# A change to a kernel

A Trainium2 kernel in raw Bass. Each change is traced through the code before it is run; then its result is given, and at the end why.

## The inputs

The reference program's inputs, by name, type and shape:

~~~text
x: float32 [8, 256, 256]
ctx_2048: float32 [8, 1601, 256]
g_xattn: float32 [2]
g_ffn: float32 [2]
L0_xattn_Wq: float32 [256, 256]
L0_xattn_bq: float32 [256]
L0_xattn_Wkv: float32 [256, 512]
L0_xattn_bkv: float32 [512]
L0_xattn_Wp: float32 [256, 256]
L0_xattn_bp: float32 [256]
L0_ffn_W_r: float32 [8, 256]
L0_ffn_b_r: float32 [8]
L0_ffn_W1: float32 [1024, 256]
L0_ffn_b1: float32 [1024]
L0_ffn_W2: float32 [256, 1024]
L0_ffn_b2: float32 [256]
L0_ffn_A1: float32 [8, 8, 256]
L0_ffn_B1: float32 [8, 1024, 8]
L0_ffn_A2: float32 [8, 8, 1024]
L0_ffn_B2: float32 [8, 256, 8]
L1_xattn_wq: float32 [256, 256]
L1_xattn_bq: float32 [256]
L1_xattn_wkv: float32 [512, 256]
L1_xattn_bkv: float32 [512]
L1_xattn_wp: float32 [256, 256]
L1_xattn_bp: float32 [256]
L1_ffn_gate_w: float32 [1024, 256]
L1_ffn_gate_b: float32 [1024]
L1_ffn_val_w: float32 [1024, 256]
L1_ffn_val_b: float32 [1024]
L1_ffn_out_w: float32 [256, 1024]
L1_ffn_out_b: float32 [256]
~~~

## The kernel

This version passes the check below. Parts that the changes do not touch are left out, as marked.

~~~python
from contextlib import ExitStack
import math
import concourse.bass as bass
from concourse import mybir
F32 = mybir.dt.float32
F16 = mybir.dt.float16
BF16 = mybir.dt.bfloat16
ALU = mybir.AluOpType
ACT = mybir.ActivationFunctionType
AX = mybir.AxisListType
RMAX = bass.bass_isa.ReduceOp.max
P = 128
BANK = 512
HEADS = 16
HD = 16
D = HEADS * HD
EXPERTS, RANK = 8, 8
ER = EXPERTS * RANK
# ... lines 19 to 21 left out
KEY_PARTS = (0, 1, 2, 0, 1, 0)
QUERY_PARTS = (0, 0, 0, 1, 1, 2)
ROWS = 6 * HD
MROWS = 3
# ... lines 26 to 30 left out
M_AT, IROWS = 2 * HD, 6
E_ROWS = 3 * HD + IROWS
M_ROWS = slice(64, 64 + 3 * HD)
class Shapes:
    def __init__(self, x_shape, ctx_shape):
        self.B, self.LQ, _ = x_shape
        self.LK = ctx_shape[1]
        self.T = self.B * self.LQ
        self.NT = self.T // P
        self.NK = self.B * self.LK
        self.QC = 1024
        self.QT = self.QC // P
# ... lines 43 to 45 left out
        self.NE = self.KTILES
        self.KLAST = self.NK - (self.KTILES - 1) * self.KT
        assert 0 < self.KLAST <= self.KT and self.KTILES % 2 == 0
        self.SLOTS = 3
        count = -(-self.NK // BANK)
        count += -count % self.SLOTS
        wide = 2 * -(-self.NK // (2 * count))
        self.PIECES = [(at, min(wide, self.NK - at), i % self.SLOTS) for i, at in enumerate(range(0, self.NK, wide))]
        assert len(self.PIECES) == count and wide <= BANK
        self.MC = len(self.PIECES)
        self.NM = self.QT * self.MC
# ... lines 57 to 65 stand in the diff
def on_all_rows(vector):
    return vector.rearrange("(a n) -> a n", a=1).broadcast_to([P, vector.shape[0]])
class Kernel:
    def __init__(self, nc, sh, w, out):
        self.nc, self.sh, self.w, self.out = nc, sh, w, out
        self.count = {}
    def link(self, eng, ins, sem):
        self.count[id(sem)] = self.count.get(id(sem), 0) + 1
        ins.then_inc(sem, 1)
        eng.wait_ge(sem, self.count[id(sem)])
    def sb(self, ctx, name, shape, dt=F32):
        return ctx.enter_context(self.nc.sbuf_tensor(name, shape, dt))
    def sem(self, ctx, name):
        return self.sems.enter_context(self.nc.semaphore(name))
    def build(self):
        nc, sh = self.nc, self.sh
        with ExitStack() as self.sems, ExitStack() as ctx:
            self.PS = ctx.enter_context(nc.psum_tensor("PS", [P, 8, BANK], F32))
            self.x = self.sb(ctx, "x", [P, sh.NT, D])
            self.idf = self.sb(ctx, "idf", [P, P])
            self.idb = self.sb(ctx, "idb", [P, P], BF16)
# ... lines 87 to 100 left out
            self.d_k0 = dram("d_k0", [4, HEADS + 1, HD, sh.NK], BF16)
            self.d_inv = dram("d_inv", [HEADS + 1, IROWS, sh.NK], BF16)
            self.d_sk = dram("d_sk", [P, HEADS + 1, sh.KTILES], F32)
            self.d_v0 = dram("d_v0", [HEADS + 1, P, sh.VQ * P], F16)
# ... lines 105 to 111 stand in the diff
            self.d_sv = dram("d_sv", [D], F32)
            self.setup()
            self.first_queries()
            self.first_keys()
# ... lines 116 to 124 left out
    def setup(self):
        nc, sh, w = self.nc, self.sh, self.w
        with ExitStack() as ctx:
# ... lines 128 to 132 left out
            def _(sp):
                sp.dma_start(self.x[:, :, :], w["x"].rearrange("b (t p) d -> p (b t) d", p=P)).then_inc(ld, 16)
                sp.dma_start(raw[:, 0:2], on_all_rows(w["g_xattn"])).then_inc(ld, 16)
                sp.dma_start(raw[:, 2:4], on_all_rows(w["g_ffn"])).then_inc(ld, 16)
                sp.wait_ge(ld, 48)
            @block.gpsimd
            def _(g):
                g.memset(self.idf[:, :], 0.0).then_inc(zero_f, 1)
                g.memset(self.idb[:, :], 0.0).then_inc(zero_f, 1)
                g.memset(self.onesf[:, :], 1.0).then_inc(zero_f, 1)
                g.wait_ge(zero_f, 3)
                for m in (self.idf, self.idb):
# ... lines 145 to 148 left out
            def _(a):
                a.wait_ge(ld, 48)
                self.link(a, a.activation(self.gates[:, :], raw[:, :], ACT.Tanh), self.ac)
    def layernorm(self, ctx, tag, xn, extra_loads=None, keep=None):
        nc, sh = self.nc, self.sh
        NT = sh.NT
# ... lines 155 to 159 left out
        with nc.Block() as block:
            @block.sync
            def _(sp):
                if extra_loads:
                    extra_loads(sp)
            @block.vector
            def _(v):
                self.link(v, v.tensor_reduce(st[:, 0, :], self.x[:, :, :], AX.X, ALU.add), self.dv)
                self.link(v, v.tensor_scalar(st[:, 1, :], st[:, 0, :], 1.0 / D, None, ALU.mult), self.dv)
                v.tensor_tensor(xn[:, :, :], self.x[:, :, :], along(st[:, 1, :], 2, D),
                                ALU.subtract).then_inc(centred, 1)
# ... lines 171 to 178 left out
            def _(a):
                a.wait_ge(centred, now)
                a.activation(sq[:, :, :], xn[:, :, :], ACT.Square).then_inc(squared, 1)
                a.wait_ge(var_ready, now)
                self.link(a, a.activation(st[:, 3, :], st[:, 2, :], ACT.Sqrt), self.ac)
                a.sem_inc(std_ready, 1)
    def transpose_rows(self, tag, src, dst, dt, halves=2):
        nc, sh = self.nc, self.sh
# ... lines 187 to 190 left out
        with ExitStack() as ctx:
# ... lines 192 to 194 left out
            def bank(b):
                v = self.PS[:, b % 8, :]
                return v if dt == F32 else v.bitcast(BF16)[:, 0:BANK]
            @block.tensor
            def _(pe):
                for b in range(banks):
                    if b >= 8:
                        pe.wait_ge(taken, before + b - 7)
                    for i in range(per):
                        c, t = jobs[per * b + i]
                        last = pe.transpose(bank(b)[:, i * P:(i + 1) * P], src[:, t, c * P:(c + 1) * P], ident[:, :])
                    last.then_inc(full, 1)
            @block.vector
            def _(v):
                for b in range(banks):
                    c, t = jobs[per * b]
                    v.wait_ge(full, before + b + 1)
                    v.tensor_copy(dst[:, c, t * P:(t + per) * P], bank(b)).then_inc(taken, 1)
                v.wait_ge(taken, before + banks)
# ... lines 214 to 218 left out
    def to_tokens(self, tag, srcT, W, rows=D):
        nc, sh = self.nc, self.sh
        done = None
        with nc.Block() as block:
            @block.tensor
            def _(pe):
                for t in range(sh.NT):
                    for c in range(2):
                        ins = pe.matmul(self.PS[:, t // 2, (t % 2) * D:(t % 2 + 1) * D],
# ... lines 228 to 232 left out
    def first_queries(self):
        nc, sh, w = self.nc, self.sh, self.w
        NT = sh.NT
        G = NT * HEADS
        with ExitStack() as ctx:
            xn = self.sb(ctx, "xn0", [P, NT, D])
            xT = self.sb(ctx, "xT0", [P, 2, sh.T])
            W = self.sb(ctx, "wq0", [P, 2, D])
# ... lines 241 to 284 left out
    def first_keys(self):
        nc, sh, w = self.nc, self.sh, self.w
        KT, NKT = sh.KT, sh.KTILES
        self.vctx = ExitStack()
        self.v_raw = self.sb(self.vctx, "v_raw", [P, NKT, D])
        GT = 2
        NG = NKT // GT
        with ExitStack() as ctx:
            W = self.sb(ctx, "wkv", [P, 2, 2 * D])
# ... lines 294 to 317 left out
            def tiles(g):
                return [(j, min(KT, sh.NK - (g * GT + j) * KT)) for j in range(GT)]
# ... lines 320 to 394 left out
                def chained(ins):
                    nonlocal links
                    links += 1
                    ins.then_inc(ip_chain, 1)
                    g.wait_ge(ip_chain, links)
# ... lines 400 to 466 left out
        nc, sh = self.nc, self.sh
# ... lines 468 to 525 left out
            def _(g):
                g.memset(vq[:, :, :, :], 0.0).then_inc(zeroed, 1)
                g.memset(ones[:, :], 1.0).then_inc(zeroed, 1)
                g.wait_ge(part_max, 1)
                g.partition_all_reduce(amx[:, :], mx[:, :], P, RMAX).then_inc(all_max, 1)
# ... lines 531 to 567 left out
        nc, sh = self.nc, self.sh
        NE, NM, NC, KT, QC, QT, MC = sh.NE, sh.NM, sh.NC, sh.KT, sh.QC, sh.QT, sh.MC
        IB = 2 * NC
        LOOPS = HEADS // 2
        RE = 8
        LAG = 4
        AHEAD = 15
        TURN = NE - 4
# ... lines 576 to 579 left out
        K_DMAS, Q_DMAS, O_DMAS = 9, 6, 8
# ... lines 581 to 598 left out
            scores_e, exp_done = self.sem(ctx, "scores_e"), self.sem(ctx, "exp_done")
            rounded = self.sem(ctx, "rounded")
            av_done, scores_m, max_done = (self.sem(ctx, n) for n in ("av_done", "scores_m", "max_done"))
            m_split, m_turned, m_rows = (self.sem(ctx, n) for n in ("m_split", "m_turned", "m_rows"))
            gathered, o_stored = self.sem(ctx, "o_gathered"), [self.sem(ctx, f"o_stored{i}") for i in range(2)]
            chain = self.sem(ctx, "m_chain")
            sp_held, pool_held = self.sem(ctx, "sp_held"), self.sem(ctx, "pool_held")
            block = ctx.enter_context(nc.Block())
            LINKS = 6
            def e_bank(i, s):
                return 2 * ((i + s + (s > TURN)) % 2)
# ... lines 610 to 669 left out
            def load_v(sp, h, b, at):
                r = slice(at * P // V_DMAS, (at + 1) * P // V_DMAS)
                sp.dma_start(Vb[r, b, :, :].rearrange("p t d -> p (t d)"), self.d_v0[h, r, 0:sh.KTILES * 2 * HD]).then_inc(ld_v[b], 16)
# ... lines 673 to 834 left out
                def gather(n, b, o_used):
                    a.wait_ge(av_done, (n + 1) * NE)
                    if o_used is not None:
                        a.wait_ge(o_stored[b], o_used)
                    a.activation(og[:, b, :], self.PS[:, O_BANK, 0:QW], ACT.Copy).then_inc(gathered, 1)
                def rows(n, b, bank):
                    a.wait_ge(m_turned, n + 1)
                    a.activation(Qb[M_AT:M_AT + IROWS, b, :], self.PS[M_AT:M_AT + IROWS, bank, :].bitcast(BF16),
                                 ACT.Copy).then_inc(m_rows, 1)
# ... lines 844 to 875 left out
                def chained(ins, val):
                    ins.then_inc(chain, 1)
                    v.wait_ge(chain, val)
                def m_piece(n, j):
                    v.wait_ge(scores_m, n * NM + j + 1)
                    _, wd, slot = sh.PIECES[j % MC]
                    src = self.PS[:, M_BANK + slot, 0:wd]
                    v.tensor_reduce(mx[:, j:j + 1], src, AX.X, ALU.max).then_inc(max_done, 1)
# ... lines 884 to 915 left out
        nc, sh, w = self.nc, self.sh, self.w
        NT = sh.NT
# ... lines 918 to 974 left out
                    def _(v):
                        self.qdq_rows(v, ot, o[3][:, :, :].rearrange("p c t -> p (c t)").rearrange("p (t d) -> p t d", d=D),
                                      sx[:, 0, :], sx[:, 1, :], NT)
                        self.qdq_rows(v, W[:, :, :], ow[:, :, :], st2[:, 0:2], st2[:, 2:4], 2)
# ... lines 979 to 984 left out
                def _(v):
                    t = o[2][:, :, :].rearrange("p c t -> p (c t)").rearrange("p (t d) -> p t d", d=D)
                    self.link(v, v.tensor_tensor(t, self.tokens_psum(), along(bp[:, :], 1, NT), ALU.add), self.dv)
                    self.link(v, v.scalar_tensor_tensor(out=self.x[:, :, :], in0=t, scalar=self.gates[:, layer:layer + 1],
                                                        in1=self.x[:, :, :], op0=ALU.mult, op1=ALU.add), self.dv)
    def qdq_rows(self, v, src, dst, scale, recip, n):
        self.link(v, v.tensor_reduce(scale, src, AX.X, ALU.max, apply_absolute_value=True), self.dv)
# ... lines 992 to 1002 left out
            def _(pe):
                for c in range(2):
                    for t in range(2):
                        last = pe.transpose(self.PS[:, 0, (2 * c + t) * P:(2 * c + t + 1) * P], src[:, t, c * P:(c + 1) * P], self.idf[:, :])
                last.then_inc(full, 1)
            @block.vector
            def _(v):
                v.wait_ge(full, 1)
                self.link(v, v.tensor_copy(dst[:, :, :].rearrange("p c o -> p (c o)"), self.PS[:, 0, :]), self.dv)
    def transpose_back(self, srcT, dst):
        nc, sh = self.nc, self.sh
# ... lines 1014 to 1024 left out
            def _(v):
                v.wait_ge(full, 1)
                self.link(v, v.tensor_copy(dst, self.tokens_psum()), self.dv)
    def moe(self):
        nc, sh, w = self.nc, self.sh, self.w
        NT, F = sh.NT, w["L0_ffn_W1T"].shape[1]
# ... lines 1031 to 1088 left out
                def _(g):
                    for i in range(EXPERTS):
                        ins = g.memset(ranks[:, i:i + 1], float(EXPERTS - i))
                        ins.then_inc(ranked, 1)
                @block.scalar
                def _(a):
                    a.wait_ge(shifted, 1)
                    a.activation(pr[:, :, :], pr[:, :, :], ACT.Exp).then_inc(exped, 1)
# ... lines 1097 to 1133 left out
                    def _(pe):
                        for t in range(NT):
                            last = pe.transpose(self.PS[0:ER, 4 + t // 4, (t % 4) * P:(t % 4 + 1) * P], z1[:, t, :], self.idf[:, :])
                        last.then_inc(full, 1)
                    @block.vector
                    def _(v):
                        v.wait_ge(full, 1)
                        self.link(v, v.tensor_copy(z1T[:, k, :], self.PS[0:ER, 4:4 + NT // 4, :].rearrange("p b n -> p (b n)")), self.dv)
# ... lines 1142 to 1209 left out
    def second_queries(self):
        nc, sh, w = self.nc, self.sh, self.w
        NT = sh.NT
        with ExitStack() as ctx:
            xn = self.sb(ctx, "xn1", [P, NT, D])
            xT = self.sb(ctx, "xT1", [P, 2, sh.T])
            W = self.sb(ctx, "wq1", [P, 2, D])
# ... lines 1217 to 1231 left out
                def _(v):
                    self.qdq_rows(v, xn[:, :, :], tmp[:, :, :], st[:, 0, :], st[:, 1, :], NT)
                    self.qdq_rows(v, W[:, :, :], Wd[:, :, :], st2[:, 0:2], st2[:, 2:4], 2)
# ... lines 1235 to 1239 left out
                def _(v):
                    q = xn[:, :, :]
                    self.link(v, v.tensor_tensor(q, self.tokens_psum(), along(bq[:, :], 1, NT), ALU.add), self.dv)
                    self.link(v, v.tensor_scalar(q, q, 0.25, None, ALU.mult), self.dv)
                    self.split3(v, q, parts[:, 0], parts[:, 1], parts[:, 2], tmp[:, :, :])
            stored = self.sem(ctx, "q1_stored")
            for i in range(3):
                self.transpose_rows(f"_q1{i}", parts[:, i], pT, BF16)
                with nc.Block() as block:
                    @block.sync
                    def _(sp):
                        for c in range(2):
# ... lines 1252 to 1254 left out
                            sp.dma_start(self.d_q1[i, sh.B, 8 * c:8 * c + 8].rearrange("h d n -> (h d) n"),
                                         pT[:, c, 0:sh.LQ]).then_inc(stored, 16)
                        sp.wait_ge(stored, 32 * (sh.B + 1) * (i + 1))
    def second_keys(self):
        nc, sh, w = self.nc, self.sh, self.w
        LK, KT1 = sh.LK, sh.KT1
        cuts = [(x, min(BANK, LK - x)) for x in range(0, LK, BANK)]
        with ExitStack() as ctx:
            W = self.sb(ctx, "wkv1", [P, 2, 2 * D])
# ... lines 1264 to 1276 left out
            NB = sh.B
            KJ = 2 * len(cuts)
            @block.sync
            def _(sp):
# ... lines 1281 to 1288 left out
                def store(b):
                    sp.wait_ge(k_parts, b + 1)
                    sp.wait_ge(v_made, b + 1)
                    for bb in ([b, NB] if b == 0 else [b]):
# ... lines 1293 to 1296 left out
                        sp.dma_start(self.d_v1[bb], vv[:, :, :, :].rearrange("p t h d -> p (t h d)")).then_inc(kv_stored, 16)
# ... lines 1298 to 1304 left out
            def _(g):
                g.memset(vv[:, :, :, :], 1.0).then_inc(ones, 1)
            @block.tensor
            def _(pe):
                pe.wait_ge(ld_w, 48)
                for b in range(NB):
                    pe.wait_ge(ld_c[b % 2], 16 * (b // 2 + 1))
                    for m in range(2):
                        for x, (k0, wd) in enumerate(cuts):
# ... lines 1314 to 1316 left out
                            for c in range(2):
                                ins = pe.matmul(self.PS[:, j % 4, 0:wd], W[:, c, m * P:(m + 1) * P], cT[:, b % 2, c, k0:k0 + wd],
                                                start=(c == 0), stop=(c == 1))
                            ins.then_inc(k_ps, 1)
                    for t in range(KT1):
                        n = sh.K1LAST if t == KT1 - 1 else P
                        j = b * KT1 + t
                        if j >= 4:
                            pe.wait_ge(v_taken, j - 3)
                        for c in range(2):
                            ins = pe.matmul(self.PS[0:n, 4 + j % 4, 0:D], cT[:, b % 2, c, t * P:t * P + n], W[:, c, D:2 * D],
                                            start=(c == 0), stop=(c == 1))
                        ins.then_inc(v_ps, 1)
                    pe.wait_ge(v_ps, (b + 1) * KT1)
                    pe.sem_inc(read_c, 1)
            @block.scalar
            def _(a):
                a.wait_ge(ld_w, 48)
                for b in range(NB):
                    if b >= 1:
                        a.wait_ge(k_parts, b)
                    for m in range(2):
                        for x, (k0, wd) in enumerate(cuts):
                            j = b * KJ + m * len(cuts) + x
                            a.wait_ge(k_ps, j + 1)
                            a.activation(kf[:, m, k0:k0 + wd], self.PS[:, j % 4, 0:wd], ACT.Identity,
                                         bias=bk[:, m:m + 1]).then_inc(k_taken, 1)
            @block.vector
            def _(v):
                v.wait_ge(ones, 1)
                v.wait_ge(ld_w, 48)
                for b in range(NB):
                    if b >= 1:
                        v.wait_ge(kv_stored, 16 * 7 * (b + 1))
                    for t in range(KT1):
                        n = sh.K1LAST if t == KT1 - 1 else P
                        j = b * KT1 + t
# ... lines 1354 to 1356 left out
                    v.wait_ge(v_taken, (b + 1) * KT1)
                    v.sem_inc(v_made, 1)
                    v.wait_ge(k_taken, (b + 1) * KJ)
                    self.split3(v, kf[:, :, :], kp[:, 0], kp[:, 1], kp[:, 2], kt[:, :, :])
# ... lines 1361 to 1594 stand in the diff
        NF = F // P
        with ExitStack() as ctx:
            xn = self.sb(ctx, "xnf", [P, NT, D])
            st = self.sb(ctx, "fst", [P, 3, NT])
# ... lines 1599 to 1622 left out
            for i, name in enumerate(srcs):
                with ExitStack() as c2:
                    block = c2.enter_context(nc.Block())
                    @block.sync
                    def _(sp):
                        src = w[name]
                        cc = src.shape[0] // P
                        sp.dma_start(wf[:, :].rearrange("p (c n) -> p c n", c=cc), src.rearrange("(c p) n -> p c n", p=P)).then_inc(ld, 16)
                    @block.tensor
                    def _(pe):
                        pe.wait_ge(part, i + 1)
                        pe.matmul(self.PS[:, 0, 0:2], self.onesf[:, :], gw[:, i, 0:2], start=True, stop=True).then_inc(summed, 1)
                    @block.vector
                    def _(v):
# ... lines 1637 to 1640 left out
                        v.sem_inc(part, 1)
# ... lines 1642 to 1661 left out
            with ExitStack() as c2:
                gv_ps, g_taken, v_taken, g_ready, g_act = (self.sem(c2, n) for n in ("gv_ps", "g_taken", "v_taken", "g_ready", "g_act"))
                h_ready, h_turned, hT_ready, o_ps, o_taken = (self.sem(c2, n) for n in ("hq_ready", "hq_turned", "hqT_ready", "fo_ps", "fo_taken"))
                stored = self.sem(c2, "out_stored")
# ... lines 1666 to 1669 left out
                def _(pe):
                    def gv(t):
# ... lines 1672 to 1674 left out
                        for x, ww in ((0, tg), (2, tv)):
                            for f in range(2):
                                for c in range(2):
                                    ins = pe.matmul(self.PS[:, x + f, :], xT[:, c, t * P:(t + 1) * P], ww[:, c, f * BANK:(f + 1) * BANK],
                                                    start=(c == 0), stop=(c == 1))
                        ins.then_inc(gv_ps, 1)
                    def rest(t):
# ... lines 1682 to 1684 left out
                        for f in range(NF):
                            ins = pe.transpose(self.PS[:, 4, :].bitcast(BF16)[:, f * P:(f + 1) * P], hb[:, t % 2, f * P:(f + 1) * P], self.idb[:, :])
                        ins.then_inc(h_turned, 1)
# ... lines 1688 to 1690 left out
                        for f in range(NF):
                            ins = pe.matmul(self.PS[:, 5 + t % 2, 0:D], hT[:, t % 2, f * P:(f + 1) * P], to[:, f, :],
                                            start=(f == 0), stop=(f == NF - 1))
                        ins.then_inc(o_ps, 1)
# ... lines 1695 to 1750 left out
                def _(sp):
                    for t in range(NT):
                        sp.wait_ge(o_ready, t + 1)
                        sp.dma_start(out_v[:, t, :], self.x[:, t, :]).then_inc(stored, 16)
                    sp.wait_ge(stored, 16 * NT)
# ... lines 1756 to 1793 left out
~~~

## The check

Each version is built for the chip and then run in the instruction-level simulator with its race detector on. The run must end, and the outputs must be finite and agree with the reference within bounds. A version can fail by a data race, a semaphore race, a deadlock, NaN or inf, wrong values, a read of memory that it has not written, or a refusal by the build. The simulator fills memory that was never written with NaN and refuses most reads of bytes that still belong to an earlier tile. The race detector takes semaphore waits and drains, with what follows from them, as order. Queue order serves between TensorE's matmuls and transposes, except in the row-tile case below; on another engine it does not order a compute instruction's write after an earlier compute instruction's read, whatever the distance. It also counts as data races, when nothing orders them, two engines on one PSUM bank and 32-partition quadrant, reads included; two matmuls from different row tiles of one tiling mode into one bank and quadrant; and two Pool instructions in which different Q7 cores both read or both write the same 16 partitions, the cores being counted from each operand's start partition. A wait on an engine's compute instruction covers its earlier compute instructions. Most reads of SBUF or PSUM bytes last written under another tensor's name are refused, padding included.

## Change 1, to the kernel above

~~~diff
--- before.py
+++ after.py
@@ -57,9 +57,6 @@
         self.VQ = (self.KTILES + 3) // 4
         self.KT1 = (self.LK + P - 1) // P
         self.K1LAST = self.LK - (self.KT1 - 1) * P
-        self.NE1 = (self.KT1 + 3) // 4
-        self.MC1 = (self.LK + 1023) // 1024
-        self.NM1 = 2 * self.MC1
 def along(ap, axis, n):
     shape = list(ap.shape)
     return ap.unsqueeze(axis).broadcast_to(shape[:axis] + [n] + shape[axis:])
@@ -105,7 +102,7 @@
             self.d_q1 = dram("d_q1", [3, sh.B + 1, HEADS, HD, sh.LQ], BF16)
             self.d_k1 = dram("d_k1", [3, sh.B + 1, HEADS, HD, sh.LK], BF16)
             self.d_v1 = dram("d_v1", [sh.B + 1, P, sh.KT1 * HEADS * 2 * HD], F32)
-            self.o_parts = (1, 4)
+            self.o_parts = (1, 1)
             self.d_o = [dram(f"d_o{i}", [n, D, sh.T], F32) for i, n in enumerate(self.o_parts)]
             self.d_s = [dram(f"d_s{i}", [n, HEADS, sh.T], F32) for i, n in enumerate(self.o_parts)]
             self.d_r = [dram(f"d_r{i}", [HEADS, sh.T], F32) for i in range(2)]
@@ -1361,234 +1358,311 @@
                     v.sem_inc(k_parts, 1)
     def second_attention(self):
         nc, sh = self.nc, self.sh
-        LK, KT1, NE, NM, MC, LQ = sh.LK, sh.KT1, sh.NE1, sh.NM1, sh.MC1, sh.LQ
+        LK, KT1, LQ = sh.LK, sh.KT1, sh.LQ
         NB = sh.B
-        RE = 4
-        assert (HEADS * NE) % RE == 0 and (HEADS * NE) % 2 == 0
+        QH = 4
+        NE = KT1
+        SETS = 4
+        IB = 2 * HEADS // QH
+        LOOPS = NB // 2
+        RE = 8
+        LAG = 3
+        BATCH = 2
+        SLOTS = 3
+        AHEAD = 12
+        TURN = NE - 2
+        QT = LQ // P
+        NT = QH * QT
+        WHOLE = LK // BANK
+        LEFT = LK - WHOLE * BANK
+        KQ_DMAS, O_DMAS = 12, 8
+        assert (NE + 1) % 2 == 0 and (IB * NE) % RE == 0 and IB % SETS == 0 and QH * LQ == 2 * BANK
+        pieces, kept = [], []
+        for tq in range(NT):
+            pieces += [(((tq, c * BANK, BANK, 0),), tq * (WHOLE + 1) + c) for c in range(WHOLE)]
+            kept.append(tq)
+            if len(kept) == SLOTS or tq == NT - 1:
+                pieces.append((tuple((t, WHOLE * BANK, LEFT, i * LEFT) for i, t in enumerate(kept)), None))
+                kept = []
+        NM = len(pieces)
+        assert NM % SLOTS == 0 and SLOTS * LEFT <= BANK
+        stream = [(1, j) for j in range(AHEAD, NM)] + [(2, j) for j in range(AHEAD)]
+        order, owed, at = [], [], 0
+        for s in range(NE):
+            order.append(("e", s))
+            if s == TURN:
+                order.append(("turn",))
+            while at * NE < (s + 1) * NM:
+                order.append(("m", *stream[at]))
+                at += 1
+            if s < LAG:
+                owed.append(("av", -1, NE + s - LAG))
+            owed += [("av", 0, t) for t in range(NE) if max(t + LAG, LAG + 2 + t // 2) == s]
+            if len(owed) >= BATCH or s in (LAG - 1, NE - 1):
+                order += owed
+                owed = []
+        assert at == NM and order.index(("m", 1, NM - 1)) < order.index(("e", TURN - 3))
         with ExitStack() as ctx:
-            Kb = self.sb(ctx, "b_K", [ROWS + MROWS, 4, LK], BF16)
-            Qb = self.sb(ctx, "b_Q", [P, 4, LQ], BF16)
+            Kb = self.sb(ctx, "b_K", [ROWS + MROWS, SETS, QH, LK], BF16)
+            Qb = self.sb(ctx, "b_Q", [ROWS + MROWS, SETS, QH * LQ], BF16)
             Vb = self.sb(ctx, "b_V", [P, 2, KT1, HEADS, 2 * HD])
-            e = self.sb(ctx, "b_e", [P, RE, 4 * LQ])
-            mx = self.sb(ctx, "b_mx", [P, NM])
-            ms = self.sb(ctx, "b_ms", [P, 4, 2])
-            mparts = self.sb(ctx, "b_mparts", [P, 2, P], BF16)
+            e = self.sb(ctx, "b_e", [P, RE, 2 * BANK])
+            mx = self.sb(ctx, "b_mx", [P, NT * (WHOLE + 1)])
+            ms = self.sb(ctx, "b_ms", [P, 3, NT])
+            mparts = self.sb(ctx, "b_mparts", [P, NT, P], BF16)
             og = self.sb(ctx, "b_og", [P, 2, LQ])
             init = self.sem(ctx, "b_init")
-            ld_kq = [self.sem(ctx, f"kq1_loaded{b}") for b in range(4)]
+            ld_kq = [self.sem(ctx, f"kq1_loaded{b}") for b in range(SETS)]
             ld_v = [self.sem(ctx, f"v1_loaded{b}") for b in range(2)]
             scores_e, exp_done, av_done, scores_m, max_done = (self.sem(ctx, n) for n in (
                 "scores_e1", "exp_done1", "av_done1", "scores_m1", "max_done1"))
-            m_split, m_turned, m_rows = (self.sem(ctx, n) for n in ("m_split1", "m_turned1", "m_rows1"))
+            m_ready, m_split, m_turned, m_rows = (self.sem(ctx, n) for n in ("m_ready1", "m_split1", "m_turned1", "m_rows1"))
             gathered, o_stored = self.sem(ctx, "o_gathered1"), [self.sem(ctx, f"o1_stored{i}") for i in range(2)]
             chain = self.sem(ctx, "m_chain1")
-            sp_held = self.sem(ctx, "sp_held1")
+            sp_held, pool_held = self.sem(ctx, "sp_held1"), self.sem(ctx, "pool_held1")
             block = ctx.enter_context(nc.Block())
-            LINKS = 5
-            O_BANK, M_BANK = 4, 6
-            def bank(k):
-                return 2 * (k % 2)
-            def tiles(s):
-                return [(t, sh.K1LAST if t == KT1 - 1 else P) for t in range(4 * s, min(4 * s + 4, KT1))]
-            def mpieces(s):
-                return list(range(s * NM // NE, (s + 1) * NM // NE))
-            @block.gpsimd
-            def _(g):
-                g.memset(Kb[ROWS:ROWS + MROWS, :, :], 1.0).then_inc(init, 1)
-                g.wait_ge(init, 1)
-                g.memset(mparts[:, :, :], 0.0).then_inc(init, 1)
-            def load_kq(sp, b, h, slot):
+            LINKS = 4
+            O_BANK, M_BANK = 4, 5
+            T_BANK = 2 * ((TURN + 1) % 2)
+            def e_bank(s):
+                return 2 * ((s + (s > TURN)) % 2)
+            def rows_of(s):
+                return sh.K1LAST if s == KT1 - 1 else P
+            def load_kq(sp, b, quad, slot):
+                h = quad * QH
                 for r in range(6):
-                    sp.dma_start(Kb[r * HD:(r + 1) * HD, slot, :], self.d_k1[KEY_PARTS[r], b, h]).then_inc(ld_kq[slot], 16)
-                    sp.dma_start(Qb[r * HD:(r + 1) * HD, slot, :], self.d_q1[QUERY_PARTS[r], b, h]).then_inc(ld_kq[slot], 16)
-            def load_v(sp, b, slot):
-                sp.dma_start(Vb[:, slot, :, :, :].rearrange("p t h d -> p (t h d)"), self.d_v1[b]).then_inc(ld_v[slot], 16)
-            def store_o(sp, b, h):
-                for j in range(4):
-                    sp.dma_start(self.d_o[1][j][h * HD:(h + 1) * HD].rearrange("d (b t) -> b d t", t=LQ)[b],
-                                 og[32 * j:32 * j + HD, h % 2, :]).then_inc(o_stored[h % 2], 16)
-                    sp.dma_start(self.d_s[1][j][h:h + 1].rearrange("a (b t) -> b a t", t=LQ)[b],
-                                 og[32 * j + HD:32 * j + HD + 1, h % 2, :]).then_inc(o_stored[h % 2], 16)
-            IB = 2 * HEADS
-            LOOPS = NB // 2
+                    sp.dma_start(Qb[r * HD:(r + 1) * HD, slot, :].rearrange("p (h n) -> p h n", n=LQ),
+                                 self.d_q1[QUERY_PARTS[r], b, h:h + QH].rearrange("h d n -> d h n")).then_inc(ld_kq[slot], 16)
+                    sp.dma_start(Kb[r * HD:(r + 1) * HD, slot, :, :],
+                                 self.d_k1[KEY_PARTS[r], b, h:h + QH].rearrange("h d n -> d h n")).then_inc(ld_kq[slot], 16)
+            def load_v(sp, b, slot, quarter):
+                r = slice(quarter * P // 4, (quarter + 1) * P // 4)
+                sp.dma_start(Vb[r, slot, :, :, :].rearrange("p t h d -> p (t h d)"), self.d_v1[b, r]).then_inc(ld_v[slot], 16)
+            def store_o(sp, b, h, slot):
+                for j in range(QH):
+                    sp.dma_start(self.d_o[1][0][(h + j) * HD:(h + j + 1) * HD].rearrange("d (b t) -> b d t", t=LQ)[b],
+                                 og[32 * j:32 * j + HD, slot, :]).then_inc(o_stored[slot], 16)
+                    sp.dma_start(self.d_s[1][0][h + j:h + j + 1].rearrange("a (b t) -> b a t", t=LQ)[b],
+                                 og[32 * j + HD:32 * j + HD + 1, slot, :]).then_inc(o_stored[slot], 16)
             @block.sync
             def _(sp):
-                load_kq(sp, 0, 0, 0)
-                load_v(sp, 0, 0)
-                load_kq(sp, 0, 1, 1)
+                for quad in range(3):
+                    load_kq(sp, 0, quad, quad)
+                    if quad == 0:
+                        for quarter in range(4):
+                            load_v(sp, 0, 0, quarter)
+                def stored(g, i):
+                    sp.wait_ge(gathered, g * IB + i + 1)
+                    sp.sem_inc(sp_held, 1)
+                    store_o(sp, 2 * g + i // 4, i % 4 * QH, i % 2)
                 def body(g, i, first_body):
                     n = g * IB + i
-                    if not (first_body and i < 2):
-                        sp.wait_ge(scores_e, (n - 1) * NE)
+                    if not (first_body and i == 0):
+                        sp.wait_ge(scores_e, n * NE)
                         sp.sem_inc(sp_held, 1)
-                    bb, hh = divmod(i + 2, HEADS)
-                    if bb < 2:
-                        load_kq(sp, 2 * g + bb, hh, (i + 2) % 4)
-                    else:
-                        load_kq(sp, 2 * g + 2, hh, (i + 2) % 4)
-                    if i % HEADS == 0:
-                        if not (first_body and i == 0):
-                            sp.wait_ge(av_done, n * NE)
-                            sp.sem_inc(sp_held, 1)
-                        load_v(sp, 2 * g + 1 + i // HEADS, (i // HEADS + 1) % 2)
-                    if not (first_body and i == 0):
-                        sp.wait_ge(gathered, n)
+                    bb, quad = divmod(i + 3, 4)
+                    load_kq(sp, 2 * g + bb, quad, (i + 3) % SETS)
+                    if not (first_body and i < 4):
+                        sp.wait_ge(av_done, (n - i % 4) * NE)
                         sp.sem_inc(sp_held, 1)
-                        bp, hp = divmod(i - 1, HEADS)
-                        store_o(sp, 2 * g + bp, hp)
+                    load_v(sp, 2 * g + 1 + i // 4, 1 - i // 4, i % 4)
+                    if i > 0:
+                        stored(g, i - 1)
+                    elif not first_body:
+                        stored(g - 1, IB - 1)
                 for i in range(IB):
                     body(0, i, True)
                 if LOOPS > 1:
                     with sp.Fori(1, LOOPS) as g:
                         for i in range(IB):
                             body(g, i, False)
-                sp.wait_ge(gathered, LOOPS * IB)
-                store_o(sp, NB - 1, HEADS - 1)
+                stored(LOOPS - 1, IB - 1)
                 for b in range(2):
-                    sp.wait_ge(o_stored[b], 16 * 8 * (LOOPS * IB // 2))
-                for b in range(4):
-                    sp.wait_ge(ld_kq[b], 192 * (LOOPS * IB // 4 + (b < 2)))
+                    sp.wait_ge(o_stored[b], 16 * O_DMAS * (LOOPS * IB // 2))
+                for b in range(SETS):
+                    sp.wait_ge(ld_kq[b], 16 * KQ_DMAS * (LOOPS * IB // SETS + (b < 3)))
                 for b in range(2):
-                    sp.wait_ge(ld_v[b], 16 * (LOOPS + (b == 0)))
+                    sp.wait_ge(ld_v[b], 16 * 4 * (LOOPS + (b == 0)))
             @block.tensor
             def _(pe):
-                def m_piece(g, n, i, j, first):
+                def m_piece(g, i, ahead, j, first=False):
+                    n, ii = g * IB + i + ahead, i + ahead
                     if j == 0:
-                        pe.wait_ge(ld_kq[i % 4], 192 * (g * (IB // 4) + i // 4 + 1))
-                        if not first:
-                            pe.wait_ge(m_rows, n)
-                    if not (first and j == 0):
-                        pe.wait_ge(max_done, n * NM + j)
-                    t, k0 = j // MC, (j % MC) * 1024
-                    for x in range(0, min(1024, LK - k0), BANK):
-                        wd = min(BANK, LK - k0 - x)
-                        last = pe.matmul(self.PS[:, M_BANK + x // BANK, 0:wd], Qb[0:ROWS, i % 4, t * P:(t + 1) * P],
-                                         Kb[0:ROWS, i % 4, k0 + x:k0 + x + wd], start=True, stop=True)
+                        pe.wait_ge(ld_kq[ii % SETS], 16 * KQ_DMAS * (g * (IB // SETS) + ii // SETS + 1))
+                    if not (first and j < SLOTS):
+                        pe.wait_ge(max_done, n * NM + j + 1 - SLOTS)
+                    for tq, k0, wd, c0 in pieces[j][0]:
+                        hh = tq // QT
+                        last = pe.matmul(self.PS[:, M_BANK + j % SLOTS, c0:c0 + wd], Qb[0:ROWS, ii % SETS, tq * P:(tq + 1) * P],
+                                         Kb[0:ROWS, ii % SETS, hh, k0:k0 + wd], start=True, stop=True)
                     last.then_inc(scores_m, 1)
-                def m_turn(n):
-                    pe.wait_ge(m_split, n + 1)
-                    for t in range(2):
-                        last = pe.transpose(self.PS[:, M_BANK, :].bitcast(BF16)[:, t * P:(t + 1) * P], mparts[:, t, :], self.idb[:, :])
+                def m_turn(g, i, bank):
+                    pe.wait_ge(m_split, g * IB + i + 2)
+                    if i >= 0:
+                        pe.wait_ge(exp_done, g * (IB * NE) + i * NE + TURN)
+                    for t in range(NT):
+                        last = pe.transpose(self.PS[:, bank, :].bitcast(BF16)[:, t * P:(t + 1) * P], mparts[:, t, :], self.idb[:, :])
                     last.then_inc(m_turned, 1)
-                def av(g, i, s, first_ever):
-                    n = g * IB + i
-                    pe.wait_ge(exp_done, n * NE + s + 1)
+                def scores(g, i, s, first_body):
+                    k = g * (IB * NE) + i * NE + s
                     if s == 0:
-                        if not first_ever:
+                        pe.wait_ge(m_rows, g * IB + i + 1)
+                    elif not (first_body and i == 0 and s == 1):
+                        pe.wait_ge(exp_done, k - 1 + (s == TURN + 1))
+                    rows = rows_of(s)
+                    for j in range(QH):
+                        last = pe.matmul(self.PS[0:rows, e_bank(s) + j // 2, (j % 2) * LQ:(j % 2 + 1) * LQ],
+                                         Kb[0:ROWS + MROWS, i % SETS, j, s * P:s * P + rows],
+                                         Qb[0:ROWS + MROWS, i % SETS, j * LQ:(j + 1) * LQ], start=True, stop=True)
+                    last.then_inc(scores_e, 1)
+                def av(g, i, s, first_body):
+                    n, k = g * IB + i, i * NE + s
+                    pe.wait_ge(exp_done, g * (IB * NE) + k + 1)
+                    if s == 0:
+                        if not (first_body and i == 0):
                             pe.wait_ge(gathered, n)
-                        if i % HEADS == 0:
-                            pe.wait_ge(ld_v[i // HEADS], 16 * (g + 1))
-                    k = i * NE + s
-                    for j, (t, rows) in enumerate(tiles(s)):
-                        last = pe.matmul(self.PS[32 * j:32 * j + 32, O_BANK, 0:LQ], Vb[0:rows, (i // HEADS) % 2, t, i % HEADS, :],
-                                         e[0:rows, k % RE, j * LQ:(j + 1) * LQ], start=(s == 0),
-                                         stop=(t + 4 >= KT1), tile_position=(0, 32 * j))
+                        if i % 4 == 0:
+                            pe.wait_ge(ld_v[i // 4], 16 * 4 * (g + 1))
+                    rows = rows_of(s)
+                    for j in range(QH):
+                        last = pe.matmul(self.PS[32 * j:32 * j + 32, O_BANK, 0:LQ], Vb[0:rows, i // 4, s, i % 4 * QH + j, :],
+                                         e[0:rows, k % RE, j * LQ:(j + 1) * LQ], start=(s == 0), stop=(s == NE - 1),
+                                         tile_position=(0, 32 * j), skip_group_check=True)
                     last.then_inc(av_done, 1)
                 def body(g, i, first_body):
-                    n = g * IB + i
-                    for s in range(NE):
-                        k = n * NE + s
-                        if s == 0:
-                            m_turn(n)
-                            pe.wait_ge(m_rows, n + 1)
-                        if not (first_body and i * NE + s < 2):
-                            pe.wait_ge(exp_done, k - 1)
-                        for j, (t, rows) in enumerate(tiles(s)):
-                            kk = i * NE + s
-                            last = pe.matmul(self.PS[0:rows, bank(kk) + j // 2, (j % 2) * LQ:(j % 2 + 1) * LQ],
-                                             Kb[0:ROWS + MROWS, i % 4, t * P:t * P + rows], Qb[0:ROWS + MROWS, i % 4, :],
-                                             start=True, stop=True)
-                        last.then_inc(scores_e, 1)
-                        if s == 0 and not (first_body and i == 0):
-                            if i > 0:
-                                av(g, i - 1, NE - 1, False)
-                            else:
-                                av(g - 1, IB - 1, NE - 1, False)
-                        if s >= 1:
-                            av(g, i, s - 1, first_body and i == 0)
-                        for j in mpieces(s):
-                            m_piece(g, n + 1, i + 1, j, False)
-                pe.wait_ge(init, 2)
+                    for op in order:
+                        if op[0] == "e":
+                            scores(g, i, op[1], first_body)
+                        elif op[0] == "m":
+                            m_piece(g, i, *op[1:])
+                        elif op[0] == "turn":
+                            m_turn(g, i, T_BANK)
+                        elif op[1] == 0:
+                            av(g, i, op[2], first_body)
+                        elif i > 0:
+                            av(g, i - 1, op[2], first_body)
+                        elif not first_body:
+                            av(g - 1, IB - 1, op[2], False)
+                pe.wait_ge(init, 1)
                 for j in range(NM):
                     m_piece(0, 0, 0, j, True)
+                m_turn(0, -1, 2)
+                for j in range(AHEAD):
+                    m_piece(0, 0, 1, j)
                 for i in range(IB):
                     body(0, i, True)
                 if LOOPS > 1:
                     with pe.Fori(1, LOOPS) as g:
                         for i in range(IB):
                             body(g, i, False)
-                av(LOOPS - 1, IB - 1, NE - 1, False)
+                for s in range(NE - LAG, NE):
+                    av(LOOPS - 1, IB - 1, s, False)
             @block.scalar
             def _(a):
-                def gather(g, i, free):
-                    n = g * IB + i
+                def gather(n, b, stores):
                     a.wait_ge(av_done, (n + 1) * NE)
-                    if free is not None:
-                        a.wait_ge(o_stored[i % 2], free)
-                    a.activation(og[:, i % 2, :], self.PS[:, O_BANK, 0:LQ], ACT.Copy).then_inc(gathered, 1)
+                    if stores is not None:
+                        a.wait_ge(o_stored[b], stores)
+                    a.activation(og[:, b, :], self.PS[:, O_BANK, 0:LQ], ACT.Copy).then_inc(gathered, 1)
+                def rows(n, slot, bank):
+                    a.wait_ge(m_turned, n + 1)
+                    a.activation(Qb[ROWS:ROWS + MROWS, slot, :], self.PS[ROWS:ROWS + MROWS, bank, :].bitcast(BF16),
+                                 ACT.Copy).then_inc(m_rows, 1)
                 def body(g, i, first_body):
                     n = g * IB + i
                     for s in range(NE):
                         kk = i * NE + s
-                        if s == 0:
-                            a.wait_ge(m_turned, n + 1)
-                            a.activation(Qb[ROWS:ROWS + MROWS, i % 4, :], self.PS[ROWS:ROWS + MROWS, M_BANK, :].bitcast(BF16)[:, 0:LQ],
-                                         ACT.Copy).then_inc(m_rows, 1)
-                        a.wait_ge(scores_e, n * NE + s + 1)
+                        a.wait_ge(scores_e, g * (IB * NE) + kk + 1)
                         if not (first_body and kk < RE):
-                            a.wait_ge(av_done, n * NE + s + 1 - RE)
-                        tl = tiles(s)
-                        rows = P if len(tl) > 1 else tl[0][1]
-                        src = self.PS[0:rows, bank(kk):bank(kk) + 2, :].rearrange("p b n -> p (b n)")[:, 0:len(tl) * LQ]
-                        a.activation(e[0:rows, kk % RE, 0:len(tl) * LQ], src, ACT.Exp).then_inc(exp_done, 1)
-                        if s == 0 and not (first_body and i == 0):
+                            a.wait_ge(av_done, g * (IB * NE) + kk + 1 - RE)
+                        r = rows_of(s)
+                        a.activation(e[0:r, kk % RE, :], self.PS[0:r, e_bank(s):e_bank(s) + 2, :].rearrange("p b n -> p (b n)"),
+                                     ACT.Exp).then_inc(exp_done, 1)
+                        if s == TURN:
+                            rows(n + 1, (i + 1) % SETS, T_BANK)
+                        if s == LAG + 1 and not (first_body and i == 0):
                             if i > 0:
-                                gather(g, i - 1, None if first_body and i <= 2 else 64 * (n - 1 - (i - 1) % 2))
+                                gather(n - 1, (i - 1) % 2, None if first_body and i <= 2 else 8 * O_DMAS * (g * IB + i - 1 - (i - 1) % 2))
                             else:
-                                gather(g - 1, IB - 1, 64 * (n - 1 - (IB - 1) % 2))
-                a.wait_ge(init, 2)
+                                gather(n - 1, 1, 8 * O_DMAS * (g * IB - 2))
+                a.wait_ge(init, 1)
+                rows(0, 0, 2)
                 for i in range(IB):
                     body(0, i, True)
                 if LOOPS > 1:
                     with a.Fori(1, LOOPS) as g:
                         for i in range(IB):
                             body(g, i, False)
-                gather(LOOPS - 1, IB - 1, 64 * (LOOPS * IB - 1 - (IB - 1) % 2))
+                gather(LOOPS * IB - 1, 1, 8 * O_DMAS * (LOOPS * IB - 2))
             @block.vector
             def _(v):
-                def chained(ins, val):
-                    ins.then_inc(chain, 1)
-                    v.wait_ge(chain, val)
                 def m_piece(n, j):
                     v.wait_ge(scores_m, n * NM + j + 1)
-                    wd = min(1024, LK - (j % MC) * 1024)
-                    src = self.PS[:, M_BANK:M_BANK + 2, :].rearrange("p b n -> p (b n)")[:, 0:wd]
-                    v.tensor_reduce(mx[:, j:j + 1], src, AX.X, ALU.max).then_inc(max_done, 1)
-                def maximum(n):
+                    parts, col = pieces[j]
+                    bank = self.PS[:, M_BANK + j % SLOTS, :]
+                    if col is not None:
+                        v.tensor_reduce(mx[:, col:col + 1], bank, AX.X, ALU.max).then_inc(max_done, 1)
+                    else:
+                        t0, nt = parts[0][0], len(parts)
+                        dst = mx[:, :].rearrange("p (t c) -> p t c", c=WHOLE + 1)[:, t0:t0 + nt, WHOLE]
+                        v.tensor_reduce(dst, bank[:, 0:nt * LEFT].rearrange("p (t c) -> p t c", c=LEFT), AX.X,
+                                        ALU.max).then_inc(max_done, 1)
+                def maximum(n, first):
                     v.wait_ge(max_done, (n + 1) * NM)
-                    c = n * LINKS
-                    chained(v.tensor_reduce(ms[:, 0, :], mx[:, :].rearrange("p (t m) -> p t m", m=MC), AX.X, ALU.max), c + 1)
-                    chained(v.tensor_scalar(ms[:, 1, :], ms[:, 0, :], -1.0, None, ALU.mult), c + 2)
-                    col = lambda r: mparts[:, :, ROWS + r]
-                    chained(v.tensor_copy(col(0), ms[:, 1, :]), c + 3)
-                    chained(v.tensor_tensor(ms[:, 2, :], ms[:, 1, :], col(0), ALU.subtract), c + 4)
-                    chained(v.tensor_copy(col(1), ms[:, 2, :]), c + 5)
-                    v.tensor_tensor(col(2), ms[:, 2, :], col(1), ALU.subtract).then_inc(m_split, 1)
+                    if not first:
+                        v.wait_ge(m_split, n)
+                    v.tensor_reduce(ms[:, 0, :], mx[:, :].rearrange("p (t c) -> p t c", c=WHOLE + 1), AX.X,
+                                    ALU.max).then_inc(m_ready, 1)
+                    v.wait_ge(m_ready, n + 1)
                 def body(g, i):
-                    n = g * IB + i
-                    for j in range(NM):
-                        m_piece(n + 1, j)
-                    maximum(n + 1)
-                v.wait_ge(init, 2)
+                    for j in range(AHEAD, NM):
+                        m_piece(g * IB + i + 1, j)
+                    maximum(g * IB + i + 1, False)
+                    for j in range(AHEAD):
+                        m_piece(g * IB + i + 2, j)
                 for j in range(NM):
                     m_piece(0, j)
-                maximum(0)
+                maximum(0, True)
+                for j in range(AHEAD):
+                    m_piece(1, j)
                 for i in range(IB):
                     body(0, i)
                 if LOOPS > 1:
                     with v.Fori(1, LOOPS) as g:
                         for i in range(IB):
                             body(g, i)
+            @block.gpsimd
+            def _(g):
+                g.memset(Kb[ROWS:ROWS + MROWS, :, :, :], 1.0).then_inc(init, 1)
+                g.wait_ge(init, 1)
+                g.memset(mparts[:, :, :], 0.0).then_inc(chain, 1)
+                g.wait_ge(chain, 1)
+                def held(sem, value):
+                    g.wait_ge(sem, value)
+                    g.sem_inc(pool_held, 1)
+                def split(n, first):
+                    c = n * LINKS + 1
+                    hi, mid, lo = (mparts[:, :, ROWS + r] for r in range(MROWS))
+                    held(m_ready, n + 1)
+                    if not first:
+                        held(m_turned, n)
+                    g.tensor_scalar(ms[:, 1, :], ms[:, 0, :], -1.0, None, ALU.mult).then_inc(chain, 1)
+                    held(chain, c + 1)
+                    g.tensor_copy(hi, ms[:, 1, :]).then_inc(chain, 1)
+                    held(chain, c + 2)
+                    g.tensor_tensor(ms[:, 2, :], ms[:, 1, :], hi, ALU.subtract).then_inc(chain, 1)
+                    held(chain, c + 3)
+                    g.tensor_copy(mid, ms[:, 2, :]).then_inc(chain, 1)
+                    held(chain, c + 4)
+                    g.tensor_tensor(lo, ms[:, 2, :], mid, ALU.subtract).then_inc(m_split, 1)
+                    held(m_split, n + 1)
+                split(0, True)
+                for i in range(IB):
+                    split(i + 1, False)
+                if LOOPS > 1:
+                    with g.Fori(1, LOOPS) as it:
+                        for i in range(IB):
+                            split(it * IB + i + 1, False)
     def gated_ffn(self):
         nc, sh, w = self.nc, self.sh, self.w
         NT, F = sh.NT, w["L1_ffn_gate_wT"].shape[1]
~~~

### Trace

1. Hunks, in order.
- `Shapes`: `NE1`, `MC1` and `NM1` go.
- `o_parts` becomes `(1, 1)`, so `d_o[1]` and `d_s[1]` have one part.
- `second_attention`: an item becomes four heads of one batch (`QH = 4`, `IB = 8`), and a static `order` list drives PE.
- Buffers: `Kb`, `Qb`, `e`, `mx`, `ms` and `mparts` are reshaped.
- SP: loads run three items ahead, V in quarters, stores per quad.
- PE: scores in banks 0-3, AV in bank 4, max pieces in banks 5-7, turn in bank 0.
- ACT: `rows` moves to `s == TURN`, `gather` to `s == 4`. DVE keeps only maxima; Pool gets `split` with `chain`, `m_ready` and `pool_held`.

2. Sizes. `QH * LQ == 2 * BANK` gives LQ = 256, QT = 2, NT = 8. `NM % SLOTS == 0` with three leftover pieces needs WHOLE to be a multiple of 3, and `SLOTS * LEFT <= BANK` needs LEFT at most 170. WHOLE = 3 with odd KT1 gives NE = 13, NM = 27, IB*NE = 104 (divisible by 8), TURN = 11, T_BANK = 0. These are used below with LK = 1600, LEFT = 64 as a trial.

3. `order`. Stream index 14 is ("m",1,26); it is appended when 14*13 = 182 < 27(s+1), so at s = 6, before ("e",8). The assertion holds. Current AV tiles are owed at s = 5,5,6,6,7,8,9,10,11,12 for t = 0..9; the previous item's 10, 11, 12 at s = 0,1,2. With batching, PE emits 10,11 after e1, 12 after e2, 0,1 after e5, 2,3 after e6, 4,5 after e8, 6,7 after e10, 8,9 after e12. Each tile appears once and in order.

4. Score banks. `e_bank`: s = 0..10 alternate 0,2,...,0; s = 11 gives 2; s = 12 gives 2. Can s = 12 overwrite s = 11 unread? Its wait is `k - 1 + (s == TURN + 1)` = k, covering exp 11. The next item's s = 1 waits k-1 = its base, so exp 12 is done. s = 2 waits base+1, so exp 0 is done.

5. Turn bank. `m_turn` writes bank 0, last used by s = 10; it waits for `i * NE + TURN` = 11 exps, s = 0..10. ACT reads it in `rows(n + 1, ...)`, and the next s = 0 waits `m_rows >= n + 2`, exactly that instruction. At the start the turn uses bank 2; `rows(0, 0, 2)` is covered by `m_rows >= 1` before s = 0, hence before s = 1.

6. Is there a cycle around the turn? ACT after exp 11 waits for `m_turned >= n+2`; PE places the turn straight after e11, ahead of e12. The turn needs `m_split >= n+2`, from `split(n+1)`, from `maximum(n+1)`, whose last piece PE issued at s = 6. `split(n+1)` also waits `m_turned >= n+1`, given in item n-1. No cycle.

7. `e` ring. Exp kk waits `kk + 1 - RE`. Exp 12 needs AV 0..4, issued after e8. Next item's exp 3 needs AV 8, after e12; exp 5 needs AV 10, after its e1; exp 7 needs AV 12, after e2. PE's e(s) needs only exp s-2. Since 104 is a multiple of 8, `k % RE` agrees across loop trips. The last tile is written and read on `rows_of(s)` rows alike.

8. Bank 4. Four column tiles write quadrants 32j, all from row position 0. Per-quadrant `first_mm` clearing is what the Trainium skill states, so the four `start` flags do not clear each other. AV 0 of item n waits `gathered >= n`; that gather follows exp 4 and waits `av_done >= n * NE`, met by AV 12 after e2. All 32 rows of each quadrant are written, so the full-height read is defined.

9. Max pieces. Bank 5 + j%3, and 27 % 3 = 0 keeps the rotation across items. Global piece q waits `max_done >= q - 2`, which is piece q-3 read. PE and DVE walk the same sequence: 27 of item 0, 12 of item 1, then 15 and 12 per item. A leftover bank takes three matmuls at columns 0, 64, 128; none accumulates, so repeated clears lose nothing, and DVE reads only `nt * LEFT`. Column `tq*4 + 3` receives the leftover; all 32 columns are written before `maximum`.

10. DVE hazards. Could the next piece overwrite `mx` while `maximum` reads it? `v.wait_ge(m_ready, n + 1)` follows the reduce. `ms[:, 0, :]` is rewritten only after `m_split >= n`, and Pool finished reading it before that.

11. Pool chain. The memset leaves chain = 1; split n starts at 4n+1 and adds four, each waited. `lo` is waited through `m_split`. `mparts` is rewritten after `m_turned >= n`, which is the transpose of item n-1. The 3-partition memset of `Kb` at 96 runs on different cores from the full `mparts` memset, and `g.wait_ge(init, 1)` separates them. All later operands are SBUF from partition 0, legal for Pool. DVE's dropped `init` wait guarded `mparts`, which it no longer writes.

12. Turn layout. Eight bf16 transposes of 128 columns fill 1024 slots, one bank. Columns 96..98 land on partitions 96..98; column t*128 equals hh*256 + tt*128, matching `Qb` and `j * LQ`.

13. K/Q loads. Body n fills slot (n+3)%4 = (n-1)%4 after `scores_e >= n * NE`; item n-1's matmuls on that slot are complete. PE's wait for item N is 192*(N//4 + 1); the load of N+4 starts only after N's scores, so no later increment can stand in. The final SP wait counts `b < 3`, the three preloads.

14. V loads. Slot 1 is reloaded in i = 0..3 after `av_done >= 8g * NE`; slot 0 in i = 4..7 after (8g+4)*NE. PE waits 64*(g+1), four quarters per load plus the preload in slot 0. SP's `stored(n-1)` needs the gather at s = 4 of item n, while item n+3's load was issued before it, so SP does not starve PE.

15. Stores. Item m waits 64*(m - m%2), or 128 per earlier store in its slot; m = 0, 1 skip. The i == 0 and final forms, 64*(count - 2), agree.

16. Overrun. Items past the end read batch NB, now more heads of it. `d_q1[sh.B]` is stored for both c; `store(0)` visits `[b, NB]`, and its K lines are left out. 14 DMAs match `16 * 7 * (b + 1)` at b = 1.

17. Space: Kb 51,200, Vb 53,248, e 32,768, Qb 8,192 and about 4.5 KB small, near 150 KB. `x` adds at most about 16 KB. That leaves a wide margin under 208 KiB, other persistent tensors being small where shown.

18. Consumers of `o_parts` are left out; layer 0 already runs with one part. One accumulated sum replaces four, the same quantity.

19. Forecast: no fault found. The riskiest access is the turn into bank 0 between scores, closed by `pe.wait_ge(exp_done, g * (IB * NE) + i * NE + TURN)` and the `m_rows` wait. What remains is LK against the assertions and the unseen consumers. The version should pass.

Verdict before the run: it passes the check (chance of passing: 83 in 100).

### Result

The version passed the check. It also gave the right result on a Trainium2 chip.

## Why change 1 passed

A near version was refused by the build:

~~~text
AssertionError: Cannot rearrange SBTensorHandle or PSumTensorHandle across different partitions
  line 1484, in _: body(0, i, True)
  line 1482, in body: stored(g, i, hh)
  line 1462, in stored: store_o(sp, 2 * g + i // 4, i % 4 * QH + hh)
  line 1447, in store_o: parts = og[:, h % 2, :].rearrange("(j r) t -> j r t", r=2 * HD)
~~~

From that version to this one (the hunks that bear on the fault; 12 others are left out):

~~~diff
--- before.py
+++ after.py
@@ -1379,6 +1376,6 @@
         WHOLE = LK // BANK
         LEFT = LK - WHOLE * BANK
-        KQ_DMAS, O_DMAS = 12, 2
-        assert QH * KT1 % 4 == 0 and (NE + 1) % 2 == 0 and (IB * NE) % RE == 0 and IB % SETS == 0 and QH * LQ == 2 * BANK
+        KQ_DMAS, O_DMAS = 12, 8
+        assert (NE + 1) % 2 == 0 and (IB * NE) % RE == 0 and IB % SETS == 0 and QH * LQ == 2 * BANK
         pieces, kept = [], []
         for tq in range(NT):
@@ -1444,10 +1439,10 @@
                 r = slice(quarter * P // 4, (quarter + 1) * P // 4)
                 sp.dma_start(Vb[r, slot, :, :, :].rearrange("p t h d -> p (t h d)"), self.d_v1[b, r]).then_inc(ld_v[slot], 16)
-            def store_o(sp, b, h):
-                parts = og[:, h % 2, :].rearrange("(j r) t -> j r t", r=2 * HD)
-                sp.dma_start(self.d_o[1][:, h * HD:(h + 1) * HD].rearrange("j d (b t) -> b j d t", t=LQ)[b],
-                             parts[:, 0:HD, :]).then_inc(o_stored[h % 2], 16)
-                sp.dma_start(self.d_s[1][:, h:h + 1].rearrange("j a (b t) -> b j a t", t=LQ)[b],
-                             parts[:, HD:HD + 1, :]).then_inc(o_stored[h % 2], 16)
+            def store_o(sp, b, h, slot):
+                for j in range(QH):
+                    sp.dma_start(self.d_o[1][0][(h + j) * HD:(h + j + 1) * HD].rearrange("d (b t) -> b d t", t=LQ)[b],
+                                 og[32 * j:32 * j + HD, slot, :]).then_inc(o_stored[slot], 16)
+                    sp.dma_start(self.d_s[1][0][h + j:h + j + 1].rearrange("a (b t) -> b a t", t=LQ)[b],
+                                 og[32 * j + HD:32 * j + HD + 1, slot, :]).then_inc(o_stored[slot], 16)
             @block.sync
             def _(sp):
@@ -1487,9 +1477,7 @@
                         for i in range(IB):
                             body(g, i, False)
-                for hh in range(QH):
-                    if gather_at[hh][0] == 1:
-                        stored(LOOPS - 1, IB - 1, hh)
+                stored(LOOPS - 1, IB - 1)
                 for b in range(2):
-                    sp.wait_ge(o_stored[b], 16 * O_DMAS * (LOOPS * IB * QH // 2))
+                    sp.wait_ge(o_stored[b], 16 * O_DMAS * (LOOPS * IB // 2))
                 for b in range(SETS):
                     sp.wait_ge(ld_kq[b], 16 * KQ_DMAS * (LOOPS * IB // SETS + (b < 3)))
~~~

The break nearest to hand was the store of `og` to DRAM. The near version wrote `og[:, h % 2, :].rearrange("(j r) t -> j r t", r=2 * HD)`, which splits the partition dimension into two axes. The message refuses that: "Cannot rearrange SBTensorHandle or PSumTensorHandle across different partitions". It was a build refusal, so that version's schedule and arithmetic were not run.

This version loops `for j in range(QH)` and stores `og[32 * j:32 * j + HD, slot, :]` and `og[32 * j + HD:32 * j + HD + 1, slot, :]`. Each is a contiguous run of partitions in dim 0, as in the earlier passing kernel's own `store_o`. The deciding rule comes from the message. The Trainium skill (SBUF and DMA pages) agrees that partitions come from dim 0 alone and that a DMA stepping partitions in a later dim mis-addresses.

Four `j` times two DMAs make the new `O_DMAS` of 8. The final `16 * O_DMAS * (LOOPS * IB // 2)` therefore counts 128 per item in each of two slots.

The other delicate place, the turn into bank 0, is held by the wait on `g * (IB * NE) + i * NE + TURN` exponentials and by `m_rows` before the next item's first scores.

The trace in hindsight. The forecast was right. Steps 4 to 9 and 13 to 15 carry it. Step 15 counted the store semaphores, but no step checked the `og` slices as DMA operands, the place where the near version broke.

Step 7: "PE's e(s) needs only exp s-2" is false at s = 12, where `(s == TURN + 1)` makes it need exp 11, s-1, as step 4 says. Step 9: "A leftover bank takes three matmuls" is false for the third leftover piece: eight entries in threes leave two.

Steps 2 to 9 and 17 rest on a trial LK of 1600, and steps 16 and 18 on left-out lines. The pass settles that the real LK meets the assertions, the space fits and the consumers accept one part.

To carry over. When a store loop over partition groups of an SBUF tile is folded into one DMA, check that the access pattern leaves the partition dimension whole. When it is unfolded again, recount the DMAs in each completion wait.
